# A change to a kernel

A Trainium2 kernel in Tile for eight cores. Each change is traced through the code before it is run; then its result is given, and at the end why.

## The inputs

From the reference program:

~~~python
kernel_name = 'mk_audio_tower_d1_tok_audfeat2048_r4_40c506'
~~~

The reference program's inputs, by name, type and shape, before any split over the cores:

~~~text
x: bfloat16 [64, 4096, 1]
L0_tok_W: bfloat16 [512, 128]
L0_tok_b: bfloat16 [512]
L0_attn_Wq: bfloat16 [3, 512, 512]
L0_attn_Wk: bfloat16 [3, 512, 512]
L0_attn_Wv: bfloat16 [3, 512, 512]
L0_attn_fc_w: bfloat16 [512, 512]
L0_attn_fc_b: bfloat16 [512]
L0_ffn_gate_w: bfloat16 [512, 8]
L0_ffn_w1: bfloat16 [8, 512, 448]
L0_ffn_w2: bfloat16 [8, 448, 512]
L0_ffn_w3: bfloat16 [8, 512, 448]
L0_ffn_sw1: bfloat16 [512, 448]
L0_ffn_sw2: bfloat16 [448, 512]
L0_ffn_sw3: bfloat16 [512, 448]
L0_ffn_expert_bias: bfloat16 [8]
~~~

## The kernel

This version passes the check below. Parts that the changes do not touch are left out, as marked.

~~~python
from contextlib import ExitStack
import ml_dtypes
import numpy as np
from concourse import bass, mybir
from concourse.libnrt import get_dma_mask_from_physical
from concourse.libnrt import ArmIdentity
F32 = mybir.dt.float32
BF = mybir.dt.bfloat16
F16 = mybir.dt.float16
AF = mybir.ActivationFunctionType
ALU = mybir.AluOpType
AX = mybir.AxisListType
I32 = mybir.dt.int32
D = 512
NB = 8
NT = 63
T = NB * NT
TP = 2 * NT
NJ = T // TP
PIECES = [
    (0, 0, D // 2), (0, D // 2, D), (1, 0, D // 2), (1, D // 2, D),
    (2, 0, D // 2), (2, D // 2, D), (3, D // 2, D), (3, 0, D // 2),
]
H = 3
E = 8
HID = 448
EPS = 1e-5
DENSE = 2
SLOTS = {2: (0, 128, 0, 0), 3: (128, 128, 1, 0), 4: (256, 96, 2, 0), 5: (352, 64, 3, 0), 6: (416, 64, 3, 64)}
NS = 480
ROWS = (128, 128, 96, 128)
def input_shard_spec():
    return {"x": (("core_a", "core_b", "hbm"), None, None)}
def _consts():
    n = 128
    ident = np.eye(n)
    tri = np.triu(np.ones((n, n)), 1)
    ones = np.ones((n, n))
    ca = np.concatenate([ident, tri, ones], axis=1).astype(np.float16)
    iota = np.broadcast_to(np.arange(n)[None, :], (n, n)).astype(np.float16)
    owner = np.zeros((4, n))
    slot = np.zeros((n, 4))
    caps = np.where(np.arange(E) < DENSE, 1e9, 0.0)
    for p, (_, w, g, q) in SLOTS.items():
        owner[g, q : q + w] = p
        slot[q : q + w, g] = np.arange(w)
        caps[p] = w
    rows = np.concatenate([np.repeat(np.arange(DENSE)[:, None], n, 1), owner]).reshape(1, -1)
    rowsel = np.zeros((E, E, n))
# ... lines 50 to 59 left out
def _ranks():
    by_rank = {}
    for k in range(512):
        a = ArmIdentity(k, n=512)
        by_rank[a.node_id_4, a.logical] = a.pa
    return by_rank
def kernel(tc, ins, outs):
# ... lines 67 to 70 left out
    names = ("ca", "iota", "rowsel", "cf", "blocks")
    cnp = dict(zip(names, _consts()))
    cdr = {k: nc.inline_tensor(a, name=k + "_d") for k, a in cnp.items()}
    groups = [list(range(8))]
    by_rank = _ranks()
    outf = out[:, :, :].rearrange("(r a) n f -> r (a n) f", r=8)
    with (
# ... lines 78 to 80 left out
        tc.sbuf_pool(name="sm", bufs=4) as sm,
        tc.psum_pool(name="acc", bufs=1) as pacc,
        tc.psum_pool(name="pw", bufs=4) as pw,
        ExitStack() as es,
    ):
        def psum(shape, dt=F32):
            return pw.tile(shape, dt, name="pw", tag="w")
        dts = {"ca": F16, "iota": F16, "rowsel": F16, "cf": F32}
        cs = {k: cp.tile(list(cnp[k].shape), dts[k], name=k) for k in dts}
        ident = cs["ca"][:, 0:128]
# ... lines 91 to 96 left out
        identb = cp.tile([128, 128], BF, name="identb")
        onesb = cp.tile([1, 128], BF, name="onesb")
        blocks = cp.tile([128, TP], BF, name="blocks")
        mhalf = cp.tile([128, 1], F32, name="mhalf")
        v.memset(mhalf[:], -0.5)
        gw = cp.tile([128, 4, E], BF, name="gw")
        ebias = cp.tile([128, E], BF, name="ebias")
        acc = [pacc.tile([128, D], F32, name=f"acc{j}") for j in range(NJ)]
        x2 = ap_.tile([TP, NJ, D], F16, name="x2")
        hS = ap_.tile([128, 4, T], BF, name="hS")
        x2T = ap_.tile([128, 4, T], F16, name="x2T")
        def acc_add(j, lhsT, rhs, cols=slice(0, D), to=None, start=False):
            nc.tensor.matmul(
                (acc[j] if to is None else to)[0 : lhsT.shape[-1], cols], lhsT, rhs,
                start=start, stop=True, skip_group_check=True,
            )
        def stats(js, neg):
            n = len(js)
            st = sm.tile([TP, n, 6], F32, name="bst", tag="bst")
            mv = sm.tile([TP, n, 2], F32, name="bmv", tag="bmv")
            rs = sm.tile([TP, n, 1], F32, name="brs", tag="brs")
            for i, j in enumerate(js):
                v.bn_stats(st[:, i, :], acc[j][0:TP, :])
            for i in range(n):
                v.bn_aggr(mv[:, i, :], st[:, i, :])
            v.tensor_scalar(mv[:, :, 1:2], mv[:, :, 1:2], EPS, None, op0=ALU.add)
            half = mhalf[0:TP, :].unsqueeze(1).to_broadcast([TP, n, 1])
            nc.gpsimd.tensor_tensor(rs[:], mv[:, :, 1:2], half, op=ALU.pow)
            res = []
            for i, j in enumerate(js):
                nm = None
                if j in neg:
                    nm = sm.tile([TP, 1], F32, name="bnm", tag="bnm")
                    nc.gpsimd.tensor_scalar(
                        nm[:], mv[:, i, 0:1], rs[:, i, :], -1.0, op0=ALU.mult, op1=ALU.mult
                    )
                res.append((mv[:, i, :], rs[:, i, :], nm))
            return res
        def normalize(dst, j, mv, rs, nm):
            if nm is None:
                v.tensor_scalar(
                    dst[0:TP, j, :], acc[j][0:TP, :], mv[:, 0:1], rs,
                    op0=ALU.subtract, op1=ALU.mult,
                )
            else:
                nc.scalar.activation(
                    dst[0:TP, j, :], acc[j][0:TP, :], AF.Identity, bias=nm[:], scale=rs
                )
        guA = wp.tile([128, E, 4, 2 * HID], BF, name="guA")
        gu_s = wp.tile([128, 4, 2 * HID], BF, name="gu_s")
        dn_s = wp.tile([128, 4, D], BF, name="dn_s")
        def load_gate_up(gu, w1, w3):
            return [
                nc.sync.dma_start(out=gu[:, :, 0:HID], in_=w1),
                nc.sync.dma_start(out=gu[:, :, HID:512], in_=w3[:, :, 384:448]),
                nc.sync.dma_start(out=gu[:, :, 512:896], in_=w3[:, :, 0:384]),
            ]
        def load_expert(gu, dn, w1, w3, w2):
            return load_gate_up(gu, w1, w3) + [
                nc.sync.dma_start(out=dn[:, 0:3, :], in_=w2[0]),
                nc.sync.dma_start(out=dn[0:64, 3, :], in_=w2[1]),
            ]
        def behind(ins, dmas):
            for d in dmas:
                tc.add_manual_dep(
                    d.ins, ins.ins.name,
                    mybir.DependencyInfo(mybir.DependencyClass.Sync, mybir.DependencyReason.DATA),
                    reason="loads behind the exchanges",
                )
        def expert_src(e):
            if isinstance(e, int) and e < 0:
                w1, w3, w2 = (ins[f"L0_ffn_sw{k}"][:, :].unsqueeze(0) for k in (1, 3, 2))
            else:
                w1, w3, w2 = (ins[f"L0_ffn_w{k}"][bass.ds(e, 1)] for k in (1, 3, 2))
            up = [w.rearrange("o (p c) n -> p (o c) n", c=4) for w in (w1, w3)]
            return (
                *up,
                (
                    w2[:, 0:384, :].rearrange("o (c p) n -> p (o c) n", p=128),
                    w2[:, 384:448, :].rearrange("o p n -> p (o n)"),
                ),
            )
        with tc.sbuf_pool(name="att", bufs=2, side="right") as at:
            bias = at.tile([1, 2, D], BF, name="bias", bufs=1)
            early = ExitStack()
            ea = early.enter_context(tc.sbuf_pool(name="early", bufs=1))
            gm0 = at.tile([128, 8, 1, 2, 128], F16, name="gm0", bufs=1)
            gm = at.tile([128, 8, 2, 2, 128], F16, name="gm", bufs=1)
            gg = at.tile([128, 8, 3, 2, 128], F16, name="gg", bufs=1)
            gm0send = ea.tile([128, 1, 2, 128], F16, name="gm0send", bufs=1)
            gmsend = ea.tile([128, 2, 2, 128], F16, name="gmsend", bufs=1)
            ggsend = ea.tile([128, 3, 2, 128], F16, name="ggsend", bufs=1)
            patchT = ea.tile([128, T + 2], BF, name="patchT", bufs=1)
            tokwT = ea.tile([128, D], BF, name="tokwT", bufs=1)
            xn = ea.tile([TP, NJ, D], F16, name="xn", bufs=1)
            xnT = at.tile([128, 4, T], F16, name="xnT", bufs=1)
            rr = "(p c) e -> p c e"
            with tc.collective(replica_groups=groups, shared_outs=[gm0[:], gm[:], gg[:]], sems=3) as cc:
                xseg = ea.tile([128, NJ, 128], BF, name="xseg", bufs=1)
                tokw = ea.tile([128, 4, 128], BF, name="tokw", bufs=1)
                xa = x[:, :, :]
                v.memset(xseg[96:128, NJ - 1, :], 0)
                nc.sync.dma_start(
                    out=xseg[:, 0:3, :],
                    in_=bass.AP(xa.tensor, 0, [[64, 128], [64 * 128, 3], [1, 128]]),
# ... lines 202 to 205 left out
                )
                nc.sync.dma_start(
                    out=tokw[:], in_=ins["L0_tok_W"][:, :].rearrange("(c p) k -> p c k", p=128)
                )
                nc.scalar.dma_start(out=cs["ca"][:], in_=cdr["ca"][:, :])
                nc.scalar.dma_start(out=bias[:, 0, :], in_=ins["L0_tok_b"][:].unsqueeze(0))
                nc.scalar.dma_start(out=bias[:, 1, :], in_=ins["L0_attn_fc_b"][:].unsqueeze(0))
                pid = nc.sync.partition_id()
                pa = nc.sync.snap((pid // 4) * 256)
                pb = nc.sync.snap((pid % 4) * 128)
                wqs = [ea.tile([128, 4, 256], BF, name=f"wqs{h}", bufs=1) for h in range(3)]
                wvs = [ea.tile([128, 4, 256], BF, name=f"wvs{h}", bufs=1) for h in range(3)]
                wks = [ea.tile([128, 4, 128], BF, name=f"wks{h}", bufs=1) for h in range(3)]
                fcs = ea.tile([128, D], BF, name="fcs", bufs=1)
                for h in range(3):
                    nc.sync.dma_start(
                        out=wqs[h][:],
                        in_=ins["L0_attn_Wq"][h].rearrange(rr, c=4)[:, :, bass.ds(pa, 256)],
                    )
                    nc.sync.dma_start(
                        out=wks[h][:],
                        in_=ins["L0_attn_Wk"][h].rearrange(rr, c=4)[:, :, bass.ds(pb, 128)],
                    )
                nc.sync.dma_start(out=fcs[:], in_=ins["L0_attn_fc_w"][bass.ds(pb, 128), :])
                for h in range(3):
                    nc.sync.dma_start(
                        out=wvs[h][:],
                        in_=ins["L0_attn_Wv"][h].rearrange(rr, c=4)[:, :, bass.ds(pa, 256)],
                    )
                idle = ea.tile([128, D], BF, name="idle", bufs=1)
                v.memset(idle[:], 0)
                pidle = psum([128, D])
                def warm(n):
                    nc.tensor.matmul(pidle[:, 0:n], idle[:, 0:128], idle[:, 0:n], start=True, stop=True)
# ... lines 240 to 244 left out
                def part_mm(lw, rw):
                    p = psum([128, 2, 128])
                    for i in range(2):
                        for dc in range(4):
                            nc.tensor.matmul(
                                p[:, i, :], lw[:, dc, i * 128 : (i + 1) * 128], rw[:, dc, :],
                                start=dc == 0, stop=dc == 3,
                            )
                    return p
                def part(dst, lw, rw, scale=1.0):
                    return nc.scalar.mul(dst, part_mm(lw, rw)[:], scale)
                def gather(k, dst, src):
                    return cc.remote_dma_broadcast_einops(
                        dst[:].rearrange("p r a b c -> p r (a b c)"),
                        src[:].rearrange("p a b c -> p (a b c)"),
                        remote_sem=cc.sems[k], repeat="R p f -> S p R f",
                    )
                def token(j):
                    nc.tensor.matmul(
                        acc[j][:], patchT[:, j * TP : j * TP + 128], tokwT[:], start=False, stop=True
                    )
                def token_bias(j):
                    nc.tensor.matmul(acc[j][:], onesb[:], bias[:, 0, :], start=True, stop=False)
                def turn_xn(j):
                    p = psum([128, 4, TP], F16)
                    for c in range(4):
                        nc.tensor.transpose(
                            p[:, c, :], xn[:, j, c * 128 : (c + 1) * 128], ident[0:TP, 0:TP]
                        )
                    (v.tensor_copy if j % 2 else nc.scalar.copy)(
                        xnT[:, :, j * TP : (j + 1) * TP], p[:]
                    )
                ET = mybir.EngineType
                with tc.manual_schedule(engines={ET.PE, ET.DVE, ET.Activation, ET.Pool}):
                    pt = psum([128, NJ, 128], BF)
                    for j in range(NJ):
                        nc.tensor.transpose(pt[:, j, :], xseg[:, j, :], identb[:])
# ... lines 282 to 307 left out
                    fcT = ea.tile([128, 4, 128], BF, name="fcT", bufs=1)
# ... lines 309 to 327 left out
                def Mw(h, ec, c):
                    g, i = (gm, h - 1) if h else (gm0, 0)
                    return g[:, (ec // 2) * 4 + c, i, ec % 2, :]
                def Gw(h, ec):
                    a = (ec // 2) * 4
                    return gg[:, a : a + 4, h, ec % 2, :]
                def scores(h):
                    QT = at.tile([128, 4, T], F16, name="QT")
# ... lines 336 to 351 left out
                    s = at.tile([TP, NJ, TP], F32, name="sm")
# ... lines 353 to 356 left out
                    nmx = sm.tile([TP, NJ], F32, name="nmx", tag="nmx")
                    den = sm.tile([TP, NJ], F32, name="den", tag="den")
                    v.tensor_reduce(nmx[:], s[:], axis=AX.X, op=ALU.max, negate=True)
                    w = at.tile([TP, NJ, TP], F16, name="w")
# ... lines 361 to 365 left out
                    rec = sm.tile([TP, NJ], F32, name="rec", tag="rec")
                    v.reciprocal(rec[:], den[:])
                    return w, rec
                def values(heads, done=None, before=None, mid=None, after=None):
                    V = {h: at.tile([TP, NJ, D], F16, name="V") for h, _ in heads}
                    steps = [(j, h, wr) for j in range(NJ) for h, wr in heads]
                    def add(i):
                        j, h, (w, _) = steps[i]
                        acc_add(j, w[:, j, :], V[h][:, j, :])
                        if done and h == heads[-1][0]:
                            done(j)
# ... lines 377 to 412 left out
            dnA = wd.tile([128, E, 4, D], BF, name="dnA")
# ... lines 414 to 418 left out
            def turn(j):
                p = psum([128, 4, TP], F16)
                for c in range(4):
                    nc.tensor.transpose(p[:, c, :], x2[:, j, c::4], ident[0:TP, 0:TP])
                return (v.tensor_copy if j == 3 else nc.scalar.copy)(
                    x2T[:, :, j * TP : (j + 1) * TP], p[:]
                )
            lgs = []
            def gate(j):
                if not lgs:
                    bank = psum([128, 2, 2 * TP])
                    lgs.append(bank[0:TP, 1, 0 : NJ * E].rearrange("p (j e) -> p j e", j=NJ))
                    lgs.append(bank[:, 0, :])
                lg = lgs[0]
                for c in range(4):
                    nc.tensor.matmul(
                        lg[:, j, :], x2T[:, c, j * TP : (j + 1) * TP], gw[:, c, :],
                        start=c == 0, stop=c == 3,
                    )
            order = es.enter_context(ExitStack())
            def fix_order(i):
                if i == 4:
                    order.enter_context(
                        tc.manual_schedule(engines={ET.PE, ET.DVE, ET.Activation, ET.Pool})
                    )
            last = []
            def done(j):
                st = stats([j], ())[0]
                if j < NJ - 1:
                    normalize(x2, j, *st)
                else:
                    last.append(st)
            values(
                [(1, wr1), (2, wr2)], done, fix_order,
                mid=lambda i: i == 7 and turn(0),
                after=lambda i: i == 7 and (turn(1), gate(0)),
            )
        with (
            tc.sbuf_pool(name="ffn", bufs=2, side="right", reuse_waits="tile") as fp,
        ):
            def hidden(i, gu, xin, dst, lo=0, hi=T, exp_table=False, later=None, between=None, bank=None,
                       at=None):
                w = hi - lo
                two = psum([128, 2, w]) if 2 * w <= 512 and i < 3 else None
                def chunk(m):
                    if bank is not None:
                        p = bank
                    else:
                        p = psum([128, w]) if two is None else two[:, m // 4, :]
                    for c in range(4):
                        nc.tensor.matmul(
                            p[:, 0:w], gu(c, m), xin[:, c, lo:hi], start=c == 0, stop=c == 3
                        )
                    return p
                n = 64 if i == 3 else 128
                g = chunk(i)
                if between:
                    between()
                u = g[64:128, :] if i == 3 else chunk(4 + i)[:, 0:w]
                if exp_table:
                    th = fp.tile([128, hi - lo], F32, name="th", tag="th", bufs=3)
                    gg = fp.tile([128, T], BF, name="sg", tag="sg", bufs=3)[:, 0 : hi - lo]
                    act = lambda: nc.scalar.activation(th[0:n, :], g[0:n, :], AF.Tanh, scale=0.5)
                    if later is None:
                        act()
                    else:
                        later.append(act)
                    steps = [
                        lambda: v.scalar_tensor_tensor(
                            gg[0:n, :], th[0:n, :], 1.0, g[0:n, :], op0=ALU.add, op1=ALU.mult
                        ),
                        lambda: v.scalar_tensor_tensor(
                            dst[0:n, i, lo:hi], gg[0:n, :], 0.5, u, op0=ALU.mult, op1=ALU.mult
                        ),
                    ]
                    if later is None:
                        for f in steps:
                            f()
                    else:
                        later.extend(steps)
                    return
                sg = fp.tile([128, T], BF, name="sg", tag="sg", bufs=3)
                nc.scalar.activation(sg[0:n, lo:hi], g[0:n, :], AF.Silu)
                if at is not None:
                    v.tensor_tensor(dst[at : at + n, lo:hi], u, sg[0:n, lo:hi], op=ALU.mult)
                elif later is None:
                    v.tensor_tensor(dst[0:n, i, lo:hi], u, sg[0:n, lo:hi], op=ALU.mult)
                else:
                    later.append(
                        lambda: v.tensor_tensor(
                            dst[0:n, i, lo:hi], u, sg[0:n, lo:hi], op=ALU.mult
                        )
                    )
            def rows_down(j, h, dn, cols=slice(0, D), to=None, ks=range(4)):
                for k in ks:
                    n = 64 if k == 3 else 128
                    acc_add(
                        j, h[0:n, k, j * TP : (j + 1) * TP], dn(n, k, cols), cols, to,
                        to is not None and k == 0,
                    )
            def shared_hidden(i, lo, hi, **how):
                hidden(i, lambda c, m: gu_s[:, c, m * 128 : (m + 1) * 128], x2T, hS, lo, hi, **how)
            def shared_down(j, ks=range(4)):
                rows_down(j, hS, lambda n, k, cols: dn_s[0:n, k, cols], ks=ks)
            R = [TP, NJ, E]
            def rt(nm, shape=R, dt=F32):
                return sm.tile(shape, dt, name=nm, tag=nm, bufs=1)
# ... lines 526 to 528 left out
            def first_half(i, **how):
                shared_hidden(i, 0, 2 * TP, exp_table=True, **how)
# ... lines 531 to 542 left out
            def bc(a):
                return a.unsqueeze(2).to_broadcast(R)
# ... lines 545 to 556 left out
            post[1]()
            v.tensor_tensor(sc[:], ex[:], bc(rec[:]), op=ALU.mult)
            post[2]()
            v.tensor_tensor(tt[:], sc[:], ebias[0:TP].unsqueeze(1).to_broadcast(R), op=ALU.add)
            post[4]()
            ix = rt("ix", R, mybir.dt.uint32)
# ... lines 563 to 571 left out
            for k in range(2):
                v.tensor_tensor(
                    sels[k][:], eidx.unsqueeze(1).to_broadcast(R), bc(ixf[:, :, k]), op=ALU.is_equal
                )
            selb = rt("selb", R, F16)
            v.tensor_tensor(selb[:], sels[0][:], sels[1][:], op=ALU.add)
            scm16 = rt("scm16", R, F16)
            v.tensor_tensor(scm16[:], sc[:], selb[:], op=ALU.mult)
            post[8]()
            scm = rt("scm")
            nc.gpsimd.tensor_tensor(scm[:], sc[:], selb[:], op=ALU.mult)
            shared_hidden(1, 2 * TP, T)
            shared_down(0, (0, 1))
# ... lines 585 to 587 left out
            shared_down(0, (3, 2))
            ct = psum([TP, E])
            for j in range(NJ):
                nc.tensor.matmul(
                    ct[:], ones[0:TP, 0:TP], selb[:, j, :], start=j == 0, stop=j == NJ - 1
                )
            RS = [TP, E, E]
# ... lines 595 to 597 left out
            oh = rt("oh", RS)
            v.scalar_tensor_tensor(key[:], ct[:], 8.0, desc8, op0=ALU.mult, op1=ALU.add)
            v.tensor_tensor(
                gt[:], key[:].unsqueeze(1).to_broadcast(RS), key[:].unsqueeze(2).to_broadcast(RS),
                op=ALU.is_gt,
            )
            v.tensor_reduce(pos[:], gt[:], axis=AX.X, op=ALU.add)
            cts = rt("cts", [TP, 1, E])
            v.tensor_copy(cts[:, 0, :], ct[:])
            posd = rt("posd", [E, E])
            posc = rt("posc", [E, 1])
            v.scalar_tensor_tensor(
                posd[:], pos[0:E, :], 1.0, ident[0:E, 0:E], op0=ALU.mult, op1=ALU.mult,
                accum_out=posc[:],
            )
            own = rt("own", [E, (DENSE + 4) * 128], F16)
            def owners(lo, hi):
                lo, hi = lo * 128, hi * 128
                v.tensor_scalar(own[:, lo:hi], owner[:, lo:hi], posc[:], None, op0=ALU.is_equal)
            owners(0, DENSE)
            def rank_rows(src):
                prT = psum([E, NJ, TP], F16)
                for j in range(NJ):
                    nc.tensor.transpose(prT[:, j, :], src[:, j, :], ident[0:TP, 0:TP])
                rT = fp.tile([E, T], F16, name="rT", tag="rT")
                nc.scalar.copy(rT[:], prT[:].rearrange("e j n -> e (j n)"))
                return rT
            def row(k, rT, sel=None):
                p = psum([128, T])
                lhsT = own[:, k * 128 : (k + 1) * 128] if sel is None else sel
                nc.tensor.matmul(p[:], lhsT, rT[:], start=True, stop=True)
                return p
# ... lines 630 to 636 left out
            def by_size(nm, src, n, eng):
                tmp = rt(nm + "t", [TP, n, E, E])
                o = rt(nm, [TP, n, E])
                for a in range(n):
                    eng.tensor_tensor(
                        tmp[:, a], src[:, a, :].unsqueeze(1).to_broadcast(RS), oh[:], op=ALU.mult
                    )
                def finish():
                    v.tensor_reduce(o[:], tmp[:], axis=AX.X, op=ALU.add)
                    return o
                return finish() if eng is v else finish
            idxp = by_size("idxp", eidx.unsqueeze(1), 1, v)
            idxi = rt("idxi", [1, E], I32)
            v.tensor_copy(idxi[:], idxp[0:1, 0, :])
            for f in late_mult:
                f()
            dn2 = fp.tile([128, D], BF, name="dnp", bufs=1)
            h2 = fp.tile([128, T], BF, name="hpair", bufs=1)
            for p in range(DENSE):
                e = nc.sync.value_load(idxi[0:1, p : p + 1], min_val=0, max_val=E - 1)
                nc.sync.dma_start(out=dn2[p * 64 : p * 64 + 64, :], in_=expert_src(e)[2][1])
            class Dense:
                def __init__(self, p, srow, tag="hD", bufs=2):
                    self.p = p
                    self.pair = isinstance(p, int)
                    sb = fp.tile([128, T], F16, name="sb", tag="sb")
                    nc.scalar.copy(sb[:], srow[:])
                    self.xs = fp.tile([128, 4, T], F16, name="xs", tag="xs")
                    for c in range(4):
                        v.tensor_tensor(self.xs[:, c, :], x2T[:, c, :], sb[:], op=ALU.mult)
                    n = 3 if self.pair else 4
                    self.h = fp.tile([128, n, T], BF, name=tag, tag=tag, bufs=bufs)
                def expert(self):
                    p = self.p
                    at = bass.ds(p, 1) if isinstance(p, int) else p
                    self.e = nc.tensor.value_load(idxi[0:1, at], min_val=0, max_val=E - 1)
                    return self
                def hidden(self, i, hi=T):
                    def gu(c, m):
                        w = guA[:, bass.ds(self.e, 1), c, m * 128 : (m + 1) * 128]
                        return w.rearrange("p o n -> p (o n)")
                    if i == 3 and self.pair:
                        hidden(i, gu, self.xs, h2, hi=hi, at=self.p * 64)
                    else:
                        hidden(i, gu, self.xs, self.h, hi=hi)
                def down(self, j, cols=slice(0, D), to=None):
                    def dn(n, k, cols):
                        return dnA[0:n, bass.ds(self.e, 1), k, cols].rearrange("p o n -> p (o n)")
                    rows_down(j, self.h, dn, cols, to, range(3) if self.pair else range(4))
                    if self.pair and self.p:
                        acc_add(j, h2[:, j * TP : (j + 1) * TP], dn2[:, cols], cols, to)
            d0 = Dense(0, row(0, scT))
            r1 = row(1, scT)
            shared_down(2)
            rk = psum([TP, NJ, E])
            nc.tensor.matmul(
                rk[:].rearrange("p j e -> p (j e)"), tri[0:TP, 0:TP],
                selb[:].rearrange("p j e -> p (j e)"), start=True, stop=False,
            )
            for j in range(NJ - 1):
                n = NJ - 1 - j
                nc.tensor.matmul(
                    rk[:, j + 1 :, :], ones[0:TP, 0:TP],
                    selb[:, j, :].unsqueeze(1).to_broadcast([TP, n, E]),
                    start=False, stop=(j == NJ - 2),
                )
            rm = rt("rm")
            rm16 = rt("rm16", R, F16)
            v.scalar_tensor_tensor(rm[:], rk[:], 1.0, selb[:], op0=ALU.add, op1=ALU.mult)
            v.tensor_scalar(rm[:], rm[:], -1.0, None, op0=ALU.add)
            v.tensor_copy(rm16[:], rm[:])
            shared_down(3)
            d0.expert()
            wx = [
                (fp.tile([128, 4, 2 * HID], BF, name=f"gu{i}", bufs=1),
                 fp.tile([128, 4, D], BF, name=f"dn{i}", bufs=1))
                for i in range(3)
            ] + [(gu_s, dn_s)]
            own_w = {}
            def reload(i):
                p = list(SLOTS)[i]
                e = nc.sync.value_load(idxi[0:1, p : p + 1], min_val=0, max_val=E - 1)
                own_w[p] = wx[i]
                load_expert(*own_w[p], *expert_src(e))
            for i in range(4):
                reload(i)
            scB = by_size("scB", scm, NJ, nc.gpsimd)
            rmB = by_size("rmB", rm, NJ, nc.gpsimd)
            d0.hidden(0)
            d1 = Dense(1, r1)
            owners(DENSE, DENSE + 4)
            rT = rank_rows(rm16)
            d0.hidden(1)
            scB, rmB = scB(), rmB()
            d0.hidden(2)
            PT = []
            def combiner(g):
                r = fp.tile([128, T], F16, name="sb", tag="sb")
                nc.scalar.copy(r[:], row(DENSE + g, rT)[:])
                PT.append(fp.tile([128, T], BF, name=f"PT{g}", tag=f"PT{g}", bufs=1))
                v.tensor_scalar(PT[g][:], r[:], c32[:, g : g + 1], None, op0=ALU.is_equal)
            PA = fp.tile([TP, NJ, NS], F16, name="PA", bufs=1)
            def dispatcher(j, eng):
                for p, (s0, w, _, _) in SLOTS.items():
                    eng.tensor_scalar(
                        PA[:, j, s0 : s0 + w], iota[0:TP, 0:w], rmB[:, j, p : p + 1],
                        scB[:, j, p : p + 1], op0=ALU.is_equal, op1=ALU.mult,
                    )
            dispatcher(2, nc.gpsimd)
            dispatcher(3, nc.gpsimd)
            d0.hidden(3)
            dispatcher(0, v)
            d1.expert()
            last_tile = (NJ - 1) * TP
            d1.hidden(0, last_tile)
            combiner(0)
            dispatcher(1, v)
            d1.hidden(1, last_tile)
            combiner(1)
            cp_ = by_size("cp", cts, 1, v)
            over = rt("over", [1, E])
            overm = rt("overm", [1, 1])
            overi = rt("overi", [1, E + 3], I32)
            overp = rt("overp", [1, 2, E])
            overl = rt("overl", [1, 2])
            v.tensor_tensor(over[:], cp_[0:1, 0, :], caps[0:1], op=ALU.subtract)
            v.tensor_reduce(overm[:], over[:], axis=AX.X, op=ALU.max)
            v.tensor_scalar(overi[:, E : E + 1], overm[:], 0.0, None, op0=ALU.is_gt)
            v.tensor_scalar(over[:], over[:], 0.0, None, op0=ALU.is_gt)
            v.tensor_tensor(overp[:, 0, :], over[:], desc8[0:1], op=ALU.mult)
            v.scalar_tensor_tensor(
                overp[:, 1, :], eidx[0:1], 1.0, over[:], op0=ALU.add, op1=ALU.mult
            )
            v.tensor_reduce(overl[:], overp[:], axis=AX.X, op=ALU.max)
            v.tensor_scalar(
                overi[:, E + 1 : E + 2], overl[:, 0:1], -1.0, float(E), op0=ALU.mult, op1=ALU.add
            )
            v.tensor_copy(overi[:, E + 2 : E + 3], overl[:, 1:2])
            d1.hidden(2, last_tile)
            combiner(2)
            d1.hidden(3, last_tile)
            combiner(3)
            d0.down(0)
            d1.down(0)
            order.close()
            anyover = nc.values_load(overi[0:1, E : E + 1], min_val=0, max_val=1)
            with tc.If(anyover > 0):
                caps4 = caps.unsqueeze(1).to_broadcast(R)
                late = rt("late")
                late16 = rt("late16", R, F16)
                v.tensor_tensor(late[:], rmB[:], caps4, op=ALU.is_ge)
                v.tensor_tensor(late16[:], late[:], scB[:], op=ALU.mult)
                lT = rank_rows(late16)
                lo, hi = (
                    nc.values_load(overi[0:1, E + k : E + k + 1], min_val=0, max_val=E - 2 + k)
                    for k in (1, 2)
                )
                with tc.For_i(lo, hi) as p:
                    p = nc.s_assert_within(
                        p, DENSE, E - 1, skip_runtime_bounds_check_because="lo <= p < hi <= E"
                    )
                    sel = rowsel[0:E, bass.ds(p, 1), :].rearrange("e o n -> e (o n)")
                    d = Dense(bass.ds(p, 1), row(0, lT, sel), "hO", 1).expert()
                    for i in range(4):
                        d.hidden(i)
                    for j in range(NJ):
                        d.down(j)
            flat = guA[:].rearrange("p e c n -> p (e c n)")
            ob = flat[0:TP, 0 : NJ * D].rearrange("p (j f) -> p j f", j=NJ)
            used = NJ * D
            recv = []
            for _, lo, hi in PIECES:
                n = 7 * (hi - lo)
                recv.append(flat[:, used : used + n].rearrange("p (r f) -> p r f", r=7))
                used += n
            for i in range(len(SLOTS) - len(wx)):
                gu = flat[:, used : used + 8 * HID].rearrange("p (c n) -> p c n", c=4)
                dn = flat[:, used + 8 * HID : used + 8 * HID + 4 * D]
                wx.append((gu, dn.rearrange("p (c n) -> p c n", c=4)))
                used += 8 * HID + 4 * D
                reload(len(wx) - 1)
            gu1 = flat[:, used : used + 8 * HID].rearrange("p (c n) -> p c n", c=4)
            e = nc.sync.value_load(idxi[0:1, 1:2], min_val=0, max_val=E - 1)
            load_gate_up(gu1, *expert_src(e)[0:2])
            order = es.enter_context(ExitStack())
            order.enter_context(tc.manual_schedule(engines={ET.PE}))
            xgA = fp.tile([128, 4, NS], F16, name="xgA", bufs=1)
            for c in range(4):
                p = psum([128, NS])
                for j in range(NJ):
                    nc.tensor.matmul(
                        p[:], x2[:, j, c::4], PA[:, j, :], start=j == 0, stop=j == NJ - 1
                    )
                (nc.scalar.copy if c % 2 else v.tensor_copy)(xgA[:, c, :], p[:])
            YA = {}
            def slots_hidden(p):
                s0, w, _, _ = SLOTS[p]
                gu = own_w[p][0]
                if w > 64:
                    G = [psum([128, 4, w]), psum([128, 3, w])]
                else:
                    both = psum([128, 7, w])
                    G = [both[:, 0:4, :], both[:, 4:7, :]]
                for m in range(7):
                    for c in range(4):
                        nc.tensor.matmul(
                            G[m // 4][:, m % 4, :], gu[:, c, m * 128 : (m + 1) * 128],
                            xgA[:, c, s0 : s0 + w], start=c == 0, stop=c == 3,
                        )
                sg = fp.tile([128, 4, w], BF, name="sgA", tag="sgA")
                nc.scalar.activation(sg[:], G[0][:], AF.Silu)
                h = fp.tile([128, 4, w], BF, name="hA", tag="hA")
                v.tensor_tensor(h[:, 0:3, :], G[1][:], sg[:, 0:3, :], op=ALU.mult)
                v.tensor_tensor(h[0:64, 3, :], G[0][64:128, 3, :], sg[0:64, 3, :], op=ALU.mult)
                return h
            def last_hidden():
                G = [psum([128, 4, TP]), psum([128, 3, TP])]
                for m in range(7):
                    for c in range(4):
                        nc.tensor.matmul(
                            G[m // 4][:, m % 4, :], gu1[:, c, m * 128 : (m + 1) * 128],
                            d1.xs[:, c, last_tile:T], start=c == 0, stop=c == 3,
                        )
                sg = fp.tile([128, 4, TP], BF, name="sgA", tag="sgA")
                nc.scalar.activation(sg[:], G[0][:], AF.Silu)
                v.tensor_tensor(
                    d1.h[:, :, last_tile:T], G[1][:], sg[:, 0:3, :], op=ALU.mult
                )
                v.tensor_tensor(
                    h2[64:128, last_tile:T], G[0][64:128, 3, :], sg[0:64, 3, :], op=ALU.mult
                )
            def slots_down(p, h):
                _, w, g, q = SLOTS[p]
                if q == 0:
                    YA[g] = fp.tile([128, D], BF, name="YA", tag="YA", bufs=4)
                y = psum([128, D])
                for k in range(4):
                    n = 64 if k == 3 else 128
                    nc.tensor.matmul(
                        y[q : q + w, :], h[0:n, k, :], own_w[p][1][0:n, k, :],
                        start=k == 0, stop=k == 3,
                    )
                nc.scalar.copy(YA[g][q : q + w, :], y[q : q + w, :])
            def combine(j, cols=slice(0, D), to=None):
                for g, n in enumerate(ROWS):
                    acc_add(j, PT[g][0:n, j * TP : (j + 1) * TP], YA[g][0:n, cols], cols, to)
            with tc.collective(replica_groups=groups, shared_outs=recv, sems=len(PIECES)) as cc:
                d0.down(1)
                prev = None
                for p in SLOTS:
                    h = slots_hidden(p)
                    if prev:
                        slots_down(*prev)
                    prev = p, h
                slots_down(*prev)
                for i, (j, lo, hi) in enumerate(PIECES):
                    eng = nc.scalar.copy if i % 2 else v.tensor_copy
                    dst = ob[:, j, lo:hi]
                    cols = slice(lo, hi)
                    if j == NJ - 1 and lo:
                        last_hidden()
                        d0.down(j)
                        w = hi - lo
                        part0 = [fp.tile([128, 2 * TP], F32, name="th", tag="th", bufs=3) for _ in range(2)]
                        halves = [slice(lo, lo + w // 2), slice(lo + w // 2, hi)]
                        for t, c in zip(part0, halves):
                            nc.scalar.copy(t[0:TP, 0 : w // 2], acc[j][0:TP, c])
                        right = psum([128, D])
                        d1.down(j, cols, right)
                        combine(j, cols, right)
                        for t, c in zip(part0, halves):
                            v.tensor_tensor(
                                ob[:, j, c], right[0:TP, c], t[0:TP, 0 : w // 2], op=ALU.add
                            )
                        continue
                    if j == NJ - 1:
                        d1.down(j, cols)
                        combine(j, cols)
                    elif lo == 0:
                        if j > 1:
                            d0.down(j)
                        if j:
                            d1.down(j)
                        combine(j)
                    eng(dst, acc[j][0:TP, cols])
                order.close()
                for arm in tc.SwitchCoreId([mybir.EngineType.Pool, mybir.EngineType.SP], n=512):
                    me = arm.logical % 8
                    rank = [by_rank[arm.node_id_4, arm.logical - me + r] for r in range(8)]
                    masks = [get_dma_mask_from_physical(r.phys, rank[0].phys) for r in rank]
                    if me:
                        for i, (j, lo, hi) in enumerate(PIECES):
                            cc.remote_dma(
                                recv[i][0:TP, me - 1, :], ob[:, j, lo:hi], remote_sem=cc.sems[i],
                                pid=rank[0].pnc, routing_id=rank[0].rid, dma_engine_mask=masks[me],
                            )
                        continue
                    cc.wait_entry_barrier(synchronizes=recv)
                    for i, (j, lo, hi) in enumerate(PIECES):
                        js = slice(j * TP, (j + 1) * TP)
                        cc.wait_inc(
                            cc.sems[i], sum(m.bit_count() for m in masks[1:]),
                            acquire=[recv[i]],
                        )
                        nc.sync.dma_start(out=outf[0, js, lo:hi], in_=ob[:, j, lo:hi])
                        nc.sync.dma_start(
                            out=outf[1:8, js, lo:hi].rearrange("r p f -> p r f"),
                            in_=recv[i][0:TP],
                        )
~~~

## The check

Each version is built for the chip and then run in the instruction-level simulator with its race detector on. The run must end, and the outputs must be finite and agree with the reference within bounds. A version can fail by a data race, a semaphore race, a deadlock, NaN or inf, wrong values, a read of memory that it has not written, or a refusal by the build. The simulator fills memory that was never written with NaN and refuses most reads of bytes that still belong to an earlier tile. Tile gives a tile its slot at its first write; tiles of one tag take their slots in the order in which the code first writes them, while other ready work may be reordered; a deadlock over slots is found when the kernel is built.

## Change 1, to the kernel above

~~~diff
--- before.py
+++ after.py
@@ -19,7 +19,7 @@
 NJ = T // TP
 PIECES = [
     (0, 0, D // 2), (0, D // 2, D), (1, 0, D // 2), (1, D // 2, D),
-    (2, 0, D // 2), (2, D // 2, D), (3, D // 2, D), (3, 0, D // 2),
+    (2, 0, D // 2), (2, D // 2, D), (3, 3 * D // 4, D), (3, D // 2, 3 * D // 4), (3, D // 4, D // 2), (3, 0, D // 4),
 ]
 H = 3
 E = 8
@@ -707,6 +707,7 @@
             v.tensor_copy(rm16[:], rm[:])
             shared_down(3)
             d0.expert()
+            last_tile = (NJ - 1) * TP
             wx = [
                 (fp.tile([128, 4, 2 * HID], BF, name=f"gu{i}", bufs=1),
                  fp.tile([128, 4, D], BF, name=f"dn{i}", bufs=1))
@@ -722,13 +723,13 @@
                 reload(i)
             scB = by_size("scB", scm, NJ, nc.gpsimd)
             rmB = by_size("rmB", rm, NJ, nc.gpsimd)
-            d0.hidden(0)
+            d0.hidden(0, last_tile)
             d1 = Dense(1, r1)
             owners(DENSE, DENSE + 4)
             rT = rank_rows(rm16)
-            d0.hidden(1)
+            d0.hidden(1, last_tile)
             scB, rmB = scB(), rmB()
-            d0.hidden(2)
+            d0.hidden(2, last_tile)
             PT = []
             def combiner(g):
                 r = fp.tile([128, T], F16, name="sb", tag="sb")
@@ -744,10 +745,9 @@
                     )
             dispatcher(2, nc.gpsimd)
             dispatcher(3, nc.gpsimd)
-            d0.hidden(3)
+            d0.hidden(3, last_tile)
             dispatcher(0, v)
             d1.expert()
-            last_tile = (NJ - 1) * TP
             d1.hidden(0, last_tile)
             combiner(0)
             dispatcher(1, v)
@@ -816,8 +816,10 @@
                 used += 8 * HID + 4 * D
                 reload(len(wx) - 1)
             gu1 = flat[:, used : used + 8 * HID].rearrange("p (c n) -> p c n", c=4)
-            e = nc.sync.value_load(idxi[0:1, 1:2], min_val=0, max_val=E - 1)
-            load_gate_up(gu1, *expert_src(e)[0:2])
+            def reload_dense(p, gu):
+                e = nc.sync.value_load(idxi[0:1, p : p + 1], min_val=0, max_val=E - 1)
+                load_gate_up(gu, *expert_src(e)[0:2])
+            reload_dense(1, gu1)
             order = es.enter_context(ExitStack())
             order.enter_context(tc.manual_schedule(engines={ET.PE}))
             xgA = fp.tile([128, 4, NS], F16, name="xgA", bufs=1)
@@ -849,21 +851,21 @@
                 v.tensor_tensor(h[:, 0:3, :], G[1][:], sg[:, 0:3, :], op=ALU.mult)
                 v.tensor_tensor(h[0:64, 3, :], G[0][64:128, 3, :], sg[0:64, 3, :], op=ALU.mult)
                 return h
-            def last_hidden():
+            def last_hidden(d, gu):
                 G = [psum([128, 4, TP]), psum([128, 3, TP])]
                 for m in range(7):
                     for c in range(4):
                         nc.tensor.matmul(
-                            G[m // 4][:, m % 4, :], gu1[:, c, m * 128 : (m + 1) * 128],
-                            d1.xs[:, c, last_tile:T], start=c == 0, stop=c == 3,
+                            G[m // 4][:, m % 4, :], gu[:, c, m * 128 : (m + 1) * 128],
+                            d.xs[:, c, last_tile:T], start=c == 0, stop=c == 3,
                         )
                 sg = fp.tile([128, 4, TP], BF, name="sgA", tag="sgA")
                 nc.scalar.activation(sg[:], G[0][:], AF.Silu)
                 v.tensor_tensor(
-                    d1.h[:, :, last_tile:T], G[1][:], sg[:, 0:3, :], op=ALU.mult
+                    d.h[:, :, last_tile:T], G[1][:], sg[:, 0:3, :], op=ALU.mult
                 )
                 v.tensor_tensor(
-                    h2[64:128, last_tile:T], G[0][64:128, 3, :], sg[0:64, 3, :], op=ALU.mult
+                    h2[d.p * 64 : d.p * 64 + 64, last_tile:T], G[0][64:128, 3, :], sg[0:64, 3, :], op=ALU.mult
                 )
             def slots_down(p, h):
                 _, w, g, q = SLOTS[p]
@@ -885,6 +887,8 @@
                 prev = None
                 for p in SLOTS:
                     h = slots_hidden(p)
+                    if not prev:
+                        reload_dense(0, wx[0][0])
                     if prev:
                         slots_down(*prev)
                     prev = p, h
@@ -893,25 +897,21 @@
                     eng = nc.scalar.copy if i % 2 else v.tensor_copy
                     dst = ob[:, j, lo:hi]
                     cols = slice(lo, hi)
-                    if j == NJ - 1 and lo:
-                        last_hidden()
-                        d0.down(j)
+                    if j == NJ - 1:
+                        if PIECES[i - 1][0] != j:
+                            last_hidden(d0, wx[0][0])
+                            last_hidden(d1, gu1)
+                            d0.down(j)
                         w = hi - lo
-                        part0 = [fp.tile([128, 2 * TP], F32, name="th", tag="th", bufs=3) for _ in range(2)]
-                        halves = [slice(lo, lo + w // 2), slice(lo + w // 2, hi)]
-                        for t, c in zip(part0, halves):
-                            nc.scalar.copy(t[0:TP, 0 : w // 2], acc[j][0:TP, c])
-                        right = psum([128, D])
-                        d1.down(j, cols, right)
-                        combine(j, cols, right)
-                        for t, c in zip(part0, halves):
-                            v.tensor_tensor(
-                                ob[:, j, c], right[0:TP, c], t[0:TP, 0 : w // 2], op=ALU.add
-                            )
-                        continue
-                    if j == NJ - 1:
-                        d1.down(j, cols)
-                        combine(j, cols)
+                        own = psum([128, D]) if lo else None
+                        if lo:
+                            t = fp.tile([128, 2 * TP], F32, name="th", tag="th", bufs=3)
+                            nc.scalar.copy(t[0:TP, 0:w], acc[j][0:TP, cols])
+                        d1.down(j, cols, own)
+                        combine(j, cols, own)
+                        if lo:
+                            v.tensor_tensor(dst, own[0:TP, cols], t[0:TP, 0:w], op=ALU.add)
+                            continue
                     elif lo == 0:
                         if j > 1:
                             d0.down(j)
~~~

### Trace

1. The diff, hunk by hunk.
 - `PIECES`: tile j=3 is split into four 128-column pieces, making 10 pieces. This touches `recv`, `sems=len(PIECES)`, the sends and the waits.
 - `last_tile` is defined earlier, with the same value, 378.
 - `d0.hidden(0..3, last_tile)`: columns 378:504 of `d0.h` and of `h2[0:64]` are no longer written there.
 - `reload_dense(p, gu)` wraps the existing value_load and `load_gate_up`; it is called for `gu1`.
 - `last_hidden(d, gu)` is generalised and reads `d.xs[:, c, 378:504]`.
 - After the first `slots_hidden`, `reload_dense(0, wx[0][0])` rewrites tile `gu0`.
 - The j=3 pieces run `last_hidden` for d0 and d1 once, then, where `lo` is not 0, use a PSUM tile called `own` and one "th" tile each.

2. Pieces and `recv`. The new widths are six of 256 and four of 128, so the sum is 6·256 + 4·128 = 2048, as before. `recv` takes 7·2048 = 14336 elements, `ob` takes 2048, and `used` ends at 16384 both before and after. `wx[4]` and `gu1` therefore keep their offsets in `guA`. The semaphores go from 8 to 10, one per piece, and each wait uses `cc.sems[i]` with the same i as its send. Each piece has its own columns of `ob`, its own `recv[i]` and its own semaphore, so no wait can be met by another piece's increment.

3. The name `own`. `own = psum([128, D]) if lo else None` rebinds the kernel-scope name that `row` and `owners` close over. Is either called afterwards? `owners` runs twice and `row` runs for the inputs of `Dense` and in `combiner`, all before the pieces loop. `slots_down`, `combine` and `last_hidden` do not use it, and `own_w` is another name. The rebinding touches nothing.

4. Refilling `gu0`. `own_w[2] = wx[0]`, and `gu = own_w[p][0]` is read only in `slots_hidden(2)`. The refill is traced after those matmuls, so it gets a WAR edge to them. `slots_down(2)` reads `own_w[2][1]`, which is `dn0`, and that is untouched. `idxi[0:1, 0:1]` was written long before. `last_hidden(d0, wx[0][0])` is traced after the DMAs, so RAW holds. The column layout is the one that `load_gate_up` gives every gate-up tile, so m=3 holds w1 columns 384:448 then w3 columns 384:448, matching the use of `G[0][64:128, 3, :]`.

5. Columns 378:504 of d0. `d0.down(3)` reads `d0.h[0:128, k, 378:504]` for k 0..2. The writer is now `last_hidden(d0, ...)`, traced just ahead. `h2[0:64, 378:504]` is written by the same call, since `d.p * 64` is 0, and `h2[64:128]` by the d1 call. The reader, `acc_add(j, h2[...], dn2...)` in `d1.down(3)`, comes later. The operands are one PSUM input and one SBUF input on VectorE, with a BF SBUF output, which is legal. `d0.down(0)`, `(1)` and `(2)` stop at column 378. Every byte has a writer before its reader.

6. j=3 accumulation. For i=6, `PIECES[5][0]` is 2, so both `last_hidden` calls and `d0.down(3)` run once; i=7, 8 and 9 skip them. For lo = 384, 256 and 128, `own` gets `start=True` at k=0 of `d1.down` and later matmuls add over the same columns. The Trainium skill's PSUM page says a first_mm clears the bits of its whole bank; each `own` tile has a bank alone, so no other group suffers. The "th" tile is 252 wide, above w=128. For lo=0 the sum goes into `acc[3][:, 0:128]`, then is copied by `eng`. The numbers agree.

7. The slots of d0's input. Question: how long must `d0.xs` live now? `self.xs = fp.tile([128, 4, T], F16, name="xs", tag="xs")` has no `bufs`, so it takes the pool's 2. `Dense` is instantiated three times in the trace: `d0`, `d1`, and inside `tc.If(anyover > 0)` / `tc.For_i(lo, hi)` as `d = Dense(bass.ds(p, 1), row(0, lT, sel), "hO", 1)`. The tag and buffer arguments there separate only `h` ("hO"); `xs` still uses tag "xs".
 - First tile, `d0.xs`: slot 0, written at `d0 = Dense(0, ...)`.
 - Second tile, `d1.xs`: slot 1. It was already read after the If, by the old `last_hidden`.
 - Third tile, in the If: it needs a slot at its first write, `v.tensor_tensor(self.xs[:, c, :], ...)`.
 Before the change, the last read of `d0.xs` was `d0.hidden(3)`, ahead of the If, so slot 0 was free. Now the last reader is `last_hidden(d0, wx[0][0])`, in the pieces loop after the If. Both slots are held when the third tile is first written. The If body is traced and scheduled whatever the runtime value of `anyover`.

8. Could that reader be scheduled ahead of the If, freeing slot 0? After the If, PE work is under `tc.manual_schedule(engines={ET.PE})`, in program order: the xgA matmuls, `d0.down(1)`, the slots, then `last_hidden(d0)`. `d0.down(1)` accumulates into `acc[1]`, which the If's `d.down(j)` also writes, so it must follow the If. `slots_hidden(6)` also reads `wx[4]`, loaded into `guA` bytes that the If's `gu` reads, so that load follows the If as well. `last_hidden(d0)` stands behind both. The If waits for a release of `d0.xs`, the release waits for `last_hidden(d0)`, and that waits for the If. `d1.xs` gives no way out: its reader comes later still. The cycle is closed.

9. Remaining tags. "sb" is copied and consumed at once in `Dense`, and its lifetime is unchanged. "hD" has two tiles with two slots, and the overflow uses "hO". "sgA" gets one more tile, read by the VectorE ops directly after it, and rotates. The four G tiles of the two `last_hidden` calls drain through ScalarE and VectorE, which do not depend on later PE work. None of these adds a second cycle.

10. Weighing. The data flow, indices and refilled weights hold up. The certain fault is the lifetime of `d0.xs`: three "xs" tiles over two slots, with both earlier ones read after the third is written. It holds on every schedule and shows when the kernel is built, ahead of any numeric check. The left-out lines of `_consts`, `scores` and `values` do not bear on it. The forecast is a slot deadlock.

Verdict before the run: it deadlocks (chance of passing: 4 in 100).

### Result

The version deadlocked.

~~~text
concourse.bass_interp.DeadlockException: Deadlock detected!
Tile xs_1303 (needed by I-1247, BassTileConditionalBlock from kernel.py::783) is waiting for a slot of tag 'xs' (without tag= or offset=, a tile's tag is its name) of pool 'ffn' (bufs=2); all of that tag's slots are held by xs_1056, xs_932.
If the tiles on a line above must be live at the same time, raise bufs= for their tag or give some of them another tag.
Core 0, ins I-1390, InstDMACopy from kernel.py::150 deadlocked waiting for instruction I-1325, InstMatmult from kernel.py::469 to complete in instruction I-1390
Core 0, ins I-1390, InstDMACopy from kernel.py::150 deadlocked waiting for instruction I-1319, InstMatmult from kernel.py::469 to complete in instruction I-1390
Core 0, ins I-1390, InstDMACopy from kernel.py::150 deadlocked waiting for instruction I-1358, InstMa
~~~

## Trying a fix

Step 7 found this fault and step 8 closed its cycle: xs_1303 is the conditional's input, and xs_932 and xs_1056, likely d0's and d1's, hold both slots. The cut message adds nothing contrary. The repair supplies a third place: tag xgA, first needed after the conditional, almost without space.

~~~diff
--- before.py
+++ after.py
@@ -662,5 +662,6 @@
                     sb = fp.tile([128, T], F16, name="sb", tag="sb")
                     nc.scalar.copy(sb[:], srow[:])
-                    self.xs = fp.tile([128, 4, T], F16, name="xs", tag="xs")
+                    xtag, xbufs = ("xgA", 1) if tag == "hO" else ("xs", 2)
+                    self.xs = fp.tile([128, 4, T], F16, name=xtag, tag=xtag, bufs=xbufs)
                     for c in range(4):
                         v.tensor_tensor(self.xs[:, c, :], x2T[:, c, :], sb[:], op=ALU.mult)
~~~

The conditional no longer asks for an "xs" slot, so d0.xs and d1.xs can both live to last_hidden. Its tile precedes xgA in code, and its last reader lies inside the conditional, so the shared slot rotates. The slot grows from 3840 to 4032 bytes per partition, 192 more, against at least 4032 for a third "xs" buffer. Remaining risks are a nearly full SBUF, ten collective semaphores and a fault hidden by the deadlock; none looks likely. Chance of passing: 82 in 100.

The patched version passed the check.

The run confirms that the patch cures the deadlock for the check with the whole change kept; the patched version was not run on a chip. It does not prove tag "xgA" the only workable place. The tag ties the first write of `xgA` to the end of the conditional block, where PSUM tag "w" already put the matmuls that feed it, so the shared tag does not hold that write any longer. No other place to mend shows.

## Why change 1 failed

Tiles of one tag are first written in code order, and a slot is free again only after the last reader of its tile. A tile first written inside a conditional block therefore needs a slot that no tile holds or, where the holder is a tile from before the block, one whose last reader can run ahead of the block. The rule comes from the check's account of Tile and from the message.

Before change 1, `d0.hidden(3)` was that reader. It let `d1.xs` be read after the block without harm.

On a chip. The build stops while the instructions are being ordered, so no program exists and nothing reaches a chip.

The trace in hindsight. Step 7 decided it, by counting the tiles of the tag and naming the moved last read, and step 8 by closing the cycle. Both hold.

The recounts agree: six pieces of 256 and four of 128 give 2048 columns, `used` ends at 16384 before the later loads, and `last_tile` is 378.

The patched version keeps the `own` rebinding, the `gu0` refill and the j=3 accumulation, and its pass supports steps 3, 4 and 6 in the simulator. The run shows no second fault.

To carry over. When a change moves the last read of a tagged tile past a conditional block, count every tile of that tag first written inside the block, and check that the slots they need are unused or are released without waiting for anything behind the block.
